# A change to a kernel

A Trainium2 kernel in raw Bass. Each change is traced through the code before it is run; then its result is given, and at the end why.

## The inputs

From the reference program:

~~~python
kernel_name = 'mk_gnn_resnorm_d2_gnn_r32_5162a4'
~~~

The reference program's inputs, by name, type and shape:

~~~text
x: float32 [50000, 128]
src: int32 [25000]
dst: int32 [25000]
edge_attr_128: float32 [25000, 128]
L0_gnn_Wl0: float32 [128, 128]
L0_gnn_bl0: float32 [128]
L0_gnn_Wr0: float32 [128, 128]
L0_gnn_Wl1: float32 [128, 128]
L0_gnn_bl1: float32 [128]
L0_gnn_Wr1: float32 [128, 128]
L0_gnn_Wl2: float32 [128, 128]
L0_gnn_bl2: float32 [128]
L0_gnn_Wr2: float32 [128, 128]
L1_gnn_Wq: float32 [128, 128]
L1_gnn_Wk: float32 [128, 128]
L1_gnn_Wv: float32 [128, 128]
L1_gnn_Wek: float32 [128, 128]
L1_gnn_Wev: float32 [128, 128]
L1_gnn_W_exp: float32 [8, 8]
L1_gnn_W_out: float32 [128, 128]
~~~

## The kernel

This version passes the check below. Parts that the changes do not touch are left out, as marked.

~~~python
from contextlib import ExitStack
import concourse.bass as bass
from concourse import mybir
F32 = mybir.dt.float32
I32 = mybir.dt.int32
BF16 = mybir.dt.bfloat16
ALU = mybir.AluOpType
ACT = mybir.ActivationFunctionType
P = 128
TPC = 4
CH = P * TPC
U = 8
BLOCK = 4
MARKS = 8
MARK_TILES = 200
LAG = 6
LINE = 256
SORT = P * LINE
LOGN = SORT.bit_length() - 1
EPS = 1e-5
RESET = -1e38
FAR = float(1 << 20)
class At:
    def __init__(self, phase, j, u, last=False, per=U):
        self.phase, self.j, self.u, self.last, self.per = phase, j, u, last, per
    def index(self):
        return self.j * self.per + self.u
    def slot(self, n):
        return self.u % n
    def use(self, n):
        return self.j * (self.per // n) + self.u // n
    def ahead(self, k):
        return At(self.phase, self.j, self.u + k, per=self.per)
    def later(self, phase, chunks):
        return At(phase, self.j, self.u + chunks, self.last)
    def item(self, n, i):
        return At(self.phase, self.j, self.u * n + i, self.last and i == n - 1, self.per * n)
    def chunk(self, n):
        return At(self.phase, self.j, self.u // n, self.last, self.per // n)
class Signal:
    def __init__(self, semaphore, name, buffers, by, phases, credit=None):
        self.n = buffers if by % 16 == 0 else 1
        self.sems = [semaphore(f"{name}{i}") for i in range(self.n)]
        self.buffers, self.by, self.phases = buffers, by, phases
        self.credit = (1 if self.n > 1 else 3 * U) if credit is None else credit
    def _had(self, phase, slot, whole):
        had = 0
        for name, chunks in self.phases:
            if name == phase and not whole:
                break
            had += -(-(chunks - slot) // self.n)
            if name == phase:
                break
        return had
    def of(self, c):
        return self.sems[c.slot(self.n)]
    def after(self, c, ago=0):
        assert ago % self.n == 0
        return (c.use(self.n) + (self._had(c.phase, c.slot(self.n), False) + 1 - ago // self.n + self.credit)) * self.by
    def free(self, c):
        return self.after(c, self.buffers)
    def earlier(self, eng, c, chunks):
        for slot in range(self.n):
            had = self._had(c.phase, slot, False) + -(-(chunks - 1 - slot) // self.n)
            eng.wait_ge(self.sems[slot], (had + self.credit) * self.by)
    def end(self, eng, phase):
        for slot in range(self.n):
            eng.wait_ge(self.sems[slot], (self._had(phase, slot, True) + self.credit) * self.by)
def run(eng, phase, stages, count, to_end=True, middle=None):
    stages = [(*one, count)[:3] for one in stages]
    whole = min(chunks - 1 - lead for lead, _, chunks in stages) // U
    def single(s):
        for lead, f, chunks in stages:
            if 0 <= s + lead < chunks:
                f(At(phase, (s + lead) // U, (s + lead) % U, to_end and s + lead == chunks - 1))
# ... lines 76 to 85 left out
def take(ap, start, n):
    return ap[start:start + n] if isinstance(start, int) else ap[bass.ds(start, n)]
def take_cols(ap, start, n):
    return ap[:, start:start + n] if isinstance(start, int) else ap[:, bass.ds(start, n)]
def by_tile(ap):
    return ap.rearrange("p (t d) -> p t d", t=TPC)
def gnn_kernel(nc, x, src, dst, ea, Wl0, bl0, Wr0, Wl1, bl1, Wr1, Wl2, bl2, Wr2,
               Wq, Wk, Wv, Wek, Wev, Wexp, Wout, out):
    N, D = x.shape
    E = src.shape[0]
    H = Wexp.shape[0]
    HD = D // H
    NC = -(-E // CH)
    NN = -(-N // CH)
    EP = NC * CH
    HALF = N // 2
    MARK_ROWS = E // MARK_TILES
    WIDE = 256
    COLS = -(-(N + 1) // WIDE)
# ... lines 105 to 107 left out
    def dram(name, shape, dt=F32):
        return nc.dram_tensor(name, shape, dt, kind="Internal").ap()
# ... lines 110 to 116 left out
    with ExitStack() as ctx:
        def sb(name, shape, dt=F32):
            return ctx.enter_context(nc.sbuf_tensor(name, shape, dt))
        def sem(name):
            return ctx.enter_context(nc.semaphore(name))
        bank = [ctx.enter_context(nc.psum_tensor(f"bank{i}", [P, CH], F32)) for i in range(8)]
# ... lines 123 to 136 left out
        hsrc = sb("hsrc", [P, EP])
        carved = [0]
        def part(shape, dt=F32):
            n = 1
            for k in shape:
                n *= k
            ap = hsrc[:, carved[0]:carved[0] + n]
            carved[0] += n
            names = " ".join("abcd"[:len(shape)])
            if len(shape) > 1:
                ap = ap.rearrange(f"p ({names}) -> p {names}", **dict(zip("abcd", shape[:-1])))
            return ap if dt == F32 else ap.bitcast(dt)
# ... lines 149 to 152 left out
        V = [part([2, LINE]) for _ in range(2)]
# ... lines 154 to 175 left out
        XN = sb("XN", [P, U, TPC, D])
        XN_flat = XN[:, :, :, :].rearrange("p s t d -> p (s t d)")
        xn_used = [0]
        def spare(shape, dt=F32):
            n = 1
            for k in shape:
                n *= k
            words = n if dt != BF16 else -(-n // 2)
            ap = XN_flat[:, xn_used[0]:xn_used[0] + words]
            xn_used[0] += words
            ap = ap if dt == F32 else ap.bitcast(dt)
            names = " ".join("abcd"[:len(shape)])
            return ap.rearrange(f"p ({names}) -> p {names}", **dict(zip("abcd", shape[:-1]))) if len(shape) > 1 else ap
# ... lines 189 to 192 left out
        high_src = spare([LINE])
        node_table = spare([2, 2, COLS], BF16)
        assert xn_used[0] <= U * CH
        GX = sb("GX", [P, U, TPC, D])
# ... lines 197 to 200 left out
        flag = sb("flag", [P, 4, CH], BF16)
        h0, h1, h2 = (sb(f"h{i}", [P, 2, CH]) for i in range(3))
        seg = sb("seg", [P, 2, CH])
# ... lines 204 to 206 left out
        marks_sum = head[0][:, 0:2 * (COLS + 1)].rearrange("p (a n) -> p a n", a=2)
# ... lines 208 to 211 left out
        marks_r = head[2][:, 2 * COLS:3 * COLS + 1]
        last_row, above, corner = (res[:, 0, i, :] for i in range(3))
# ... lines 214 to 223 left out
        PL = part([U, 3, TPC, D])
        carved[0] = 0
        GP = part([U, TPC, D])
        GD = part([U, TPC, D])
# ... lines 228 to 241 left out
        W_FILES = [Wl0, Wr0, Wl1, Wr1, Wl2, Wr2, Wv, Wout, Wq, Wk, Wek, Wev]
        T_L, T_R, T_V, T_OUT, T_NOUT = (0, 2, 4), (1, 3, 5), 6, 7, 8
        V_SRC_A, V_DST_A, V_PUT_A, V_ID_B, V_SRC_B, V_PUT_B, V_HIGH_B, V_INV, V_HIGH_A = range(9)
        VALUE_BANK = (5, 0, 1, 2, 3, 4, 0, 1, 5)
        VALUE_AFTER = (0, 0, 0, 0, 0, 0, 2, 3, 1)
        CONST = 10
# ... lines 248 to 253 left out
        dve_step = sem("dve_step")
# ... lines 255 to 270 left out
        marks_in = sem("marks_in")
        marks_turned = sem("marks_turned")
        table_ready = sem("table_ready")
        low_made = sem("low_made")
# ... lines 275 to 279 left out
        def signal(name, buffers, by, phases, credit=None):
            signals.append(Signal(sem, name, buffers, by, phases, credit))
            return signals[-1]
        LOOK = [("mean0", NC), ("dst", NC)]
# ... lines 284 to 286 left out
        MEANS = [(f"mean{i}", NC) for i in range(3)]
        CHAIN = [("dense", NN), ("dst", NC)]
        NODES = [("dense", NN), ("attend", NN)]
        NORM = [("dense", NN), ("dst", NC), ("attend", 3 * NC)]
        DST, ATT, REST = [("dst", NC)], [("attend", NC)], [("rest", NC)]
        ATT2, ATT3 = [("attend", 2 * NC)], [("attend", 3 * NC)]
        POOLED = [*MEANS, ("dst", NC)]
        idx_ready = signal("idx_ready", U, 1, POOLED + ATT)
        put_ready = signal("put_ready", U, 1, DST + REST)
        gathered = signal("gathered", U, 64, MEANS + DST + ATT, 0)
        m_turned = signal("m_turned", 2, 1, MEANS)
        m_h = signal("m_h", 2, 1, MEANS)
        m_seg = signal("m_seg", 2, 1, MEANS)
        m_prod = signal("m_prod", 2, 1, MEANS)
        m_scaled = signal("m_scaled", 2, 1, MEANS)
# ... lines 302 to 336 left out
        def norm_slot(c):
            return c.slot(3 if c.phase == "attend" else 2)
        def norm_rows(c):
            return by_tile(bank[6 if c.u % 3 else 7][:, :]) if c.phase == "attend" else res[:, norm_slot(c), :, :]
        def normed_by(c):
            if c.phase != "attend":
                return n_done, c, 2
            if c.u % 3 == 0:
                return n_done, c.chunk(3), 1
            return n_node, c.chunk(3).item(2, c.u % 3 - 1), 2
        def wait_normed(eng, c):
            sig, what, _ = normed_by(c)
            eng.wait_ge(sig.of(what), sig.after(what))
        def wait_norm_slot(eng, c):
            sig, what, ago = normed_by(c)
            eng.wait_ge(sig.of(what), sig.after(what, ago))
        def hold(eng, name):
            eng.sem_inc(held[name], 1)
        def file_rows(table, rows, c):
            return take(table, rows - CH if c.last else c.index() * CH, CH).rearrange("(q t) d -> q t d", t=TPC)
        def sorted_rows(table, c):
            return take(table, c.index() * CH, CH).rearrange("(t q) d -> q t d", q=P)
        def on_all(row, c):
            return take(row, c.index() * CH, CH).rearrange("(a n) -> a n", a=1).to_broadcast([P, CH])
        def first(f):
            return lambda c: f(At("dense", c.j, c.u))
        def second(f):
            return lambda c: f(c.later("dense", NC))
        plan = []
# ... lines 366 to 376 left out
        def _(sp):
# ... lines 378 to 417 left out
            def low_load(c):
                sp.wait_ge(look_hot.of(c), look_hot.after(c, 2))
                hold(sp, "sp")
                sp.dma_start(low_all[:, c.slot(2), :], on_all(low_row[c.phase == "dst"], c)).then_inc(low_in.of(c), 16)
            def x_load(c):
                sp.wait_ge(added.of(c), added.after(c, U))
                hold(sp, "sp")
                sp.dma_start(XN[:, c.slot(U), :, :], file_rows(x, N, c)).then_inc(x_in.of(c), 16)
            def x_store(c):
                if c.last:
                    x_out.earlier(sp, c, NN)
                sp.wait_ge(n_done.of(c), n_done.after(c))
                hold(sp, "sp")
                sp.dma_start(file_rows(xp, N, c), normed[:, c.slot(4), :, :]).then_inc(x_out.of(c), 16)
            def flag_load(c):
                sig = m_seg if c.phase != "attend" else a_step1
                sp.wait_ge(sig.of(c), sig.after(c, 4))
                hold(sp, "sp")
                sp.dma_start(flag[:, c.slot(4), :], on_all(reset_row if c.phase == "attend" else same_row, c)).then_inc(flag_in.of(c), 16)
            def prod_store(c):
                sp.wait_ge(m_scaled.of(c), m_scaled.after(c))
                hold(sp, "sp")
                sp.dma_start(sorted_rows(prod_table[int(c.phase[-1])], c), prod[:, c.slot(4), :, :]).then_inc(m_stored.of(c), 16)
            run(sp, "mean0", [(LAG + 3, flag_load), (2, low_load), (LAG, prod_store)], NC)
            look_done.end(sp, "mean0")
            run(sp, "mean1", [(6, flag_load), (8, first(x_load)), (1, prod_store), (0, first(x_store))], NC)
# ... lines 444 to 446 left out
            def pl_load(c):
                sp.wait_ge(u2_done.of(c), u2_done.after(c, U))
                hold(sp, "sp")
                sp.wait_ge(added.of(c), added.after(c, U))
                hold(sp, "sp")
                for i in range(3):
                    sp.dma_start(PL[:, c.slot(U), i, :, :], sorted_rows(prod_table[i], c)).then_inc(pl_in.of(c), 16)
# ... lines 454 to 456 left out
            def node_load(half):
                def f(c):
                    node = c.item(2, half)
                    sp.wait_ge(f_turned.of(node), f_turned.after(node, U))
                    sp.dma_start(XN[:, node.slot(U), :, :], file_rows(xp, N, node)).then_inc(x_in.of(node), 16)
                return f
            def att_store(i):
                def f(c):
                    item = c.item(3, i)
                    if item.last:
                        x_out.earlier(sp, item, 3 * NC)
                    wait_normed(sp, item)
                    to = sorted_rows(attended, c) if i == 0 else file_rows(out, N, c.item(2, i - 1))
                    sp.dma_start(to, normed[:, item.slot(4), :, :]).then_inc(x_out.of(item), 16)
                return f
# ... lines 472 to 474 left out
            def rest_load(c):
                sp.wait_ge(put_free.of(c), put_free.after(c, U))
                hold(sp, "sp")
                sp.dma_start(XN[:, c.slot(U), :, :], sorted_rows(attended, c)).then_inc(x_in.of(c), 16)
# ... lines 479 to 482 left out
        def _(pool):
# ... lines 484 to 488 left out
            pool.iota(pos[:, :], pattern=[[1, LINE]], base=0, channel_multiplier=LINE).then_inc(pool_const, 1)
            pool.iota(step_i[:, :], pattern=[[1, WIDE]], base=0, channel_multiplier=0).then_inc(pool_const, 1)
            pool.iota(row_i[:, :], pattern=[[128, 2]], base=0, channel_multiplier=1).then_inc(pool_const, 1)
            for to in (last_row, corner):
# ... lines 493 to 501 left out
            def stage(c, signal_, *copies):
                first, count = c.slot(U), BLOCK if not isinstance(c.j, int) else min(BLOCK, NC - c.index())
                for to, cols in copies:
                    last = pool.tensor_copy(to[:, first:first + BLOCK, :].rearrange("p c t -> p (c t)"),
                                            take_cols(cols, c.index() * TPC, BLOCK * TPC))
                last.then_inc(signal_.of(c), count)
            def block_of(f):
                return lambda c: f(c) if c.u % BLOCK == 0 else None
            def gather(buf, table, idx, c, sig):
                for t in range(TPC):
                    pool.indirect_dma_start(buf[:, c.slot(U), t, :], None, table,
                                            bass.IndirectOffsetOnAxis(ap=idx[:, c.slot(U), t:t + 1], axis=0)).then_inc(sig.of(c), 16)
            pool.wait_ge(value_kept, 1)
            def mean_stage(c):
                end = c.ahead(BLOCK - 1)
                pool.wait_ge(m_turned.of(end), m_turned.after(end, U))
                if c.phase == "mean1":
                    more = BLOCK - 1 if not isinstance(c.j, int) else min(BLOCK, NC - c.index()) - 1
                    pool.wait_ge(look_done.of(c), look_done.after(At("mean0", c.j, c.u + more)))
                stage(c, idx_ready, (idx_a, col_i[:, V_SRC_A, :] if c.phase == "mean0" else lookup[:, :]))
            def mean_gather(c):
                pool.wait_ge(idx_ready.of(c), idx_ready.after(c))
                pool.wait_ge(m_turned.of(c), m_turned.after(c, U))
                hold(pool, "pool")
                gather(GX, x if c.phase == "mean0" else prod_table[int(c.phase[-1]) - 1], idx_a, c, gathered)
# ... lines 527 to 531 left out
            def dst_stage(c):
                end = c.ahead(BLOCK - 1)
                pool.wait_ge(t_done.of(end), t_done.after(end, U))
                hold(pool, "pool")
                stage(c, idx_ready, (idx_a, col_i[:, V_DST_A, :]))
            def dst_gather(c):
                pool.wait_ge(idx_ready.of(c), idx_ready.after(c))
                pool.wait_ge(added.of(c), added.after(c, U))
                hold(pool, "pool")
                gather(GX, x, idx_a, c, gathered)
            def put_stage(c):
                stage(c, put_ready, (idx_b, col_i[:, V_PUT_A if c.phase == "dst" else V_PUT_B, :]))
# ... lines 544 to 559 left out
            def settle(c):
                pool.wait_ge(put_done.of(c), put_done.after(c))
                hold(pool, "pool")
                pool.sem_inc(put_free.of(c), 1)
# ... lines 564 to 568 left out
            def rows_used(c):
                item = c.item(3, 2)
                pool.wait_ge(a_turned.of(item), a_turned.after(item, 3 * U))
            def att_stage(c):
                rows_used(c.ahead(BLOCK - 1))
                hold(pool, "pool")
                stage(c, idx_ready, (idx_c, col_i[:, V_SRC_B, :]), (idx_a, col_i[:, V_ID_B, :]), (idx_d, lookup))
            def att_gather(c):
                pool.wait_ge(idx_ready.of(c), idx_ready.after(c))
                rows_used(c)
                hold(pool, "pool")
                gather(GX, ea, idx_a, c, ea_got)
                gather(GP, xp, idx_c, c, gathered)
                gather(GD, xp, idx_d, c, dst_got)
# ... lines 583 to 587 left out
        def _(pe):
            def turn_in(dst, src):
                return pe.transpose(dst, src, ident[0:src.shape[0], 0:src.shape[0]])
# ... lines 591 to 595 left out
            def mark(n):
                for f in range(marked[0], min(marked[0] + n, MARK_TILES)):
                    pe.wait_ge(mark_made, f + 1)
                    for half in range(2):
                        last = pe.matmul(bank[6 + half][:, 0:COLS], mark_a[0:MARK_ROWS, f % MARKS, half * P:(half + 1) * P],
                                         mark_b[0:MARK_ROWS, f % MARKS, 0:COLS], start=f == 0, stop=f == MARK_TILES - 1)
                    last.then_inc(mark_used, 1)
                marked[0] = min(marked[0] + n, MARK_TILES)
# ... lines 604 to 617 left out
            def value_turn(i):
                if VALUE_AFTER[i]:
                    pe.wait_ge(value_kept, VALUE_AFTER[i])
                for a in range(2):
                    last = turn_in(bank[VALUE_BANK[i]][:, a * P:(a + 1) * P], value[:, i, a * P:(a + 1) * P])
                last.then_inc(value_turned, 1)
            pe.wait_ge(value_ready, 1)
            value_turn(V_SRC_A)
            pe.wait_ge(w_ready, 1)
            pe.matmul(bank[4][:, 0:D], wt[:, T_V, :], wraw[:, W_OUT, :], start=True, stop=True).then_inc(vo_done, 1)
            pe.wait_ge(carry_made, 1)
            for i in range(2):
# ... lines 630 to 636 left out
            pe.wait_ge(cols_ready, 1)
            def rows_turned(rows, c):
                pe.wait_ge(t_kept.of(c), t_kept.after(c, 1))
                for t in range(TPC):
                    last = turn_in(bank[0][:, t * P:(t + 1) * P], rows[:, c.slot(U), t, 0:D])
                last.then_inc(t_done.of(c), 1)
            def chain_t(c):
                if c.phase == "dst":
                    pe.wait_ge(gathered.of(c), gathered.after(c))
                    rows_turned(GX, c)
                else:
                    pe.wait_ge(x_in.of(c), x_in.after(c))
                    rows_turned(XN, c)
            def layer(i, c, psum, before, kept_before, done, kept):
                pe.wait_ge(kept_before.of(c), kept_before.after(c))
                pe.wait_ge(kept.of(c), kept.after(c, 1))
                dst_phase = c.phase == "dst"
                last = pe.matmul(psum[:, :], wt[:, T_R[i], :], before[:, c.slot(2), :], start=True, stop=not dst_phase)
                if dst_phase:
                    pe.wait_ge(pl_in.of(c), pl_in.after(c))
                    for t in range(TPC):
                        last = pe.matmul(psum[:, t * P:(t + 1) * P], PL[:, c.slot(U), i, t, :], ident[:, :],
                                         start=False, stop=t == TPC - 1)
                last.then_inc(done.of(c), 1)
            def chain_1(c):
                layer(0, c, bank[1], h0, t_kept, u1_done, u1_kept)
            def chain_2(c):
                layer(1, c, bank[2], h1, u1_kept, u2_done, u2_kept)
            def chain_y(c):
                pe.wait_ge(u2_kept.of(c), u2_kept.after(c))
                pe.wait_ge(added.of(c), added.free(c))
                y = bank[6 + c.slot(2)]
                pe.matmul(y[:, :], ones3[:, :], b2row[:, :, :].rearrange("k t d -> k (t d)"), start=True, stop=False)
                for t in range(TPC):
                    last = pe.matmul(y[:, t * P:(t + 1) * P], h2[:, c.slot(2), t * P:(t + 1) * P], wt[:, T_R[2], :],
                                     start=False, stop=t == TPC - 1)
                last.then_inc(y_done.of(c), 1)
            def mean_turn(c):
                pe.wait_ge(gathered.of(c), gathered.after(c))
                pe.wait_ge(m_h.of(c), m_h.after(c, 1))
                psum = bank[5]
                if c.phase == "mean0":
                    for t in range(TPC):
                        last = turn_in(psum[:, t * P:(t + 1) * P], GX[:, c.slot(U), t, 0:D])
                else:
                    i = int(c.phase[-1]) - 1
                    pe.matmul(psum[:, :], wt[:, T_R[i], :], take_cols(hsrc, c.index() * CH, CH), start=True, stop=False)
                    for t in range(TPC):
                        last = pe.matmul(psum[:, t * P:(t + 1) * P], GX[:, c.slot(U), t, 0:D], ident[:, :],
                                         start=False, stop=t == TPC - 1)
                last.then_inc(m_turned.of(c), 1)
            def mean_prod(c):
                pe.wait_ge(m_seg.of(c), m_seg.after(c))
                pe.wait_ge(m_scaled.of(c), m_scaled.free(c))
                for t in range(TPC):
                    last = pe.matmul(bank[3 + c.slot(2)][:, t * P:(t + 1) * P], seg[:, c.slot(2), t * P:(t + 1) * P],
                                     wt[:, T_L[int(c.phase[-1])], :], start=True, stop=True)
                last.then_inc(m_prod.of(c), 1)
            def table_sums():
                pe.wait_ge(marks_in, 1)
                pe.matmul(bank[2][:, 0:COLS + 1], last_row[:, :], marks_sum[:, 1, :], start=True, stop=True).then_inc(marks_turned, 1)
                pe.wait_ge(marks_in, 2)
                pe.matmul(bank[0][:, 0:COLS], above[:, :], marks_g[:, 0, :], start=True, stop=True)
                pe.matmul(bank[1][:, 0:COLS], above[:, :], marks_g[:, 1, :], start=True, stop=False)
                pe.matmul(bank[1][:, 0:COLS], corner[:, :], marks_g[:, 0, :], start=False, stop=True).then_inc(marks_turned, 1)
                pe.wait_ge(table_ready, 1)
            def look_banks(c):
                return ((0, 1), (2, 6))[c.slot(2)] if c.phase == "mean0" else (3, 4)
            def look_up(c):
                pe.wait_ge(look_hot.of(c), look_hot.after(c))
                pe.wait_ge(look_done.of(c), look_done.after(c, 2 if c.phase == "mean0" else 1))
                if c.phase == "mean0":
                    pairs = [(hot[:, c.slot(2), a, :], node_table[:, a, b, :]) for a in range(2) for b in range(2)]
                else:
                    pairs = [(hot[:, c.slot(2), 0, :], dst_table[:, b, :]) for b in range(2)]
                width = COLS if c.phase == "mean0" else WIDE
                for t in range(TPC):
                    to = bank[look_banks(c)[t // 2]][:, t % 2 * width:(t % 2 + 1) * width]
                    for k, (rows, table) in enumerate(pairs):
                        last = pe.matmul(to, rows[:, t * P:(t + 1) * P], table, start=k == 0, stop=k == len(pairs) - 1)
                last.then_inc(look_sum.of(c), 1)
            for i in range(3):
                if i == 0:
                    run(pe, "mean0", [(LAG + 1, mean_turn), (0, look_up), (LAG, mean_prod)], NC, middle=table_sums)
                    look_done.end(pe, "mean0")
                else:
                    dense = first if i == 1 else second
                    run(pe, f"mean{i}", [(1, mean_prod), (3, mean_turn), (4, dense(chain_t)), (3, dense(chain_1)),
                                         (2, dense(chain_2)), (1, dense(chain_y))], NC)
                m_h.end(pe, f"mean{i}")
            m_scaled.end(pe, "mean2")
            run(pe, "dst", [(9, look_up), (4, chain_t), (3, chain_1), (2, chain_2), (1, chain_y)], NC)
            added.end(pe, "dst")
            look_done.end(pe, "dst")
            def att_turn(i):
                rows, sig = ((GX, ea_got), (GP, gathered), (GD, dst_got))[i]
                def f(c):
                    item = c.item(3, i)
                    pe.wait_ge(sig.of(c), sig.after(c))
                    pe.wait_ge(a_kept.of(item), a_kept.free(item))
                    for t in range(TPC):
                        last = turn_in(bank[0][:, t * P:(t + 1) * P], rows[:, c.slot(U), t, 0:D])
                    last.then_inc(a_turned.of(item), 1)
                return f
            def node_turn(half):
                def f(c):
                    node = c.item(2, half)
                    pe.wait_ge(x_in.of(node), x_in.after(node))
                    pe.wait_ge(f_kept.of(node), f_kept.free(node))
                    for t in range(TPC):
                        last = turn_in(bank[1][:, t * P:(t + 1) * P], XN[:, node.slot(U), t, :])
                    last.then_inc(f_turned.of(node), 1)
                return f
            def att_qkv(c):
                s, kept = c.slot(2), c.item(3, 2)
                pe.wait_ge(a_kept.of(kept), a_kept.after(kept))
                pe.wait_ge(a_qk.of(c), a_qk.free(c))
                pe.matmul(bank[2][:, :], wraw[:, W_Q, :], src_t[:, c.slot(4), :], start=True, stop=True)
                pe.matmul(bank[3][:, :], wraw[:, W_K, :], h2[:, s, :], start=True, stop=False)
                pe.matmul(bank[3][:, :], wraw[:, W_EK, :], h0[:, s, :], start=False, stop=True).then_inc(a_qk_psum.of(c), 1)
                pe.wait_ge(a_v.of(c), a_v.free(c))
                pe.matmul(bank[4][:, :], wraw[:, W_V, :], h2[:, s, :], start=True, stop=False)
                pe.matmul(bank[4][:, :], wraw[:, W_EV, :], h0[:, s, :], start=False, stop=True).then_inc(a_v_psum.of(c), 1)
            def att_logit(c):
                pe.wait_ge(a_qk.of(c), a_qk.after(c))
                pe.wait_ge(a_num.of(c), a_num.after(c, 1))
                pe.matmul(bank[5][:, :], wexp_rep[:, :, :].rearrange("p h d -> p (h d)"), qk[:, :],
                          start=True, stop=True).then_inc(a_logit.of(c), 1)
            def att_y(c):
                item = c.item(3, 0)
                y = bank[7]
                pe.wait_ge(a_agg.of(c), a_agg.after(c))
                pe.wait_ge(n_done.of(c), n_done.after(c, 1))
                for t in range(TPC):
                    pe.matmul(y[:, t * P:(t + 1) * P], src_t[:, c.slot(4), t * P:(t + 1) * P], wt[:, T_OUT, :], start=True, stop=False)
                    last = pe.matmul(y[:, t * P:(t + 1) * P], agg[:, c.slot(2), t * P:(t + 1) * P], wt[:, T_NOUT, :],
                                     start=False, stop=True)
                last.then_inc(y_done.of(item), 1)
            def node_y(half):
                def f(c):
                    item, node = c.item(3, 1 + half), c.item(2, half)
                    pe.wait_ge(f_kept.of(node), f_kept.after(node))
                    pe.wait_ge(n_node.of(node), n_node.after(node, 1))
                    for t in range(TPC):
                        last = pe.matmul(bank[6][:, t * P:(t + 1) * P],
                                         node_t[:, node.slot(4), t * P:(t + 1) * P], wt[:, T_OUT, :], start=True, stop=True)
                    last.then_inc(y_done.of(item), 1)
                return f
# ... lines 785 to 787 left out
        def _(act):
# ... lines 789 to 792 left out
            for f in range(MARK_TILES):
                if f >= MARKS:
                    act.wait_ge(mark_used, f - MARKS + 1)
                act.activation(mark_a[0:MARK_ROWS, f % MARKS, :], count[0:MARK_ROWS, :], ACT.Sign, bias=mark_bias[0:MARK_ROWS, 0, f:f + 1])
                act.activation(mark_b[0:MARK_ROWS, f % MARKS, 0:COLS], count[0:MARK_ROWS, 0:COLS], ACT.Sign,
                               bias=mark_bias[0:MARK_ROWS, 1, f:f + 1]).then_inc(mark_made, 1)
            act.wait_ge(cols_ready, 1)
            act.wait_ge(rows_out, 64)
            def keep_t(c):
                act.wait_ge(t_done.of(c), t_done.after(c))
                act.wait_ge(u1_done.of(c), u1_done.free(c))
                act.activation(h0[:, c.slot(2), :], bank[0][:, :], ACT.Copy).then_inc(t_kept.of(c), 1)
            def keep_1(c):
                act.wait_ge(u1_done.of(c), u1_done.after(c))
                act.wait_ge(u2_done.of(c), u2_done.free(c))
                act.activation(h1[:, c.slot(2), :], bank[1][:, :], ACT.Relu, bias=bcol[:, 0:1]).then_inc(u1_kept.of(c), 1)
            def keep_2(c):
                act.wait_ge(u2_done.of(c), u2_done.after(c))
                act.wait_ge(y_done.of(c), y_done.free(c))
                act.activation(h2[:, c.slot(2), :], bank[2][:, :], ACT.Relu, bias=bcol[:, 1:2]).then_inc(u2_kept.of(c), 1)
            def inverse_root(c):
                s = norm_slot(c)
                act.wait_ge(n_aggr.of(c), n_aggr.after(c))
                act.activation(logv[:, s, :], mv[:, s, :, 1], ACT.Ln, bias=eps[:, 0:1]).then_inc(n_log.of(c), 1)
                act.wait_ge(n_log.of(c), n_log.after(c))
                wait_norm_slot(act, c)
                act.activation(rstd[:, s, :], logv[:, s, :], ACT.Exp, scale=-0.5).then_inc(n_rstd.of(c), 1)
            def mean_keep(c):
                act.wait_ge(m_turned.of(c), m_turned.after(c))
                i = int(c.phase[-1])
                h = take_cols(hsrc, c.index() * CH, CH)
                if i == 0:
                    act.activation(h, bank[5][:, :], ACT.Copy).then_inc(m_h.of(c), 1)
                else:
                    act.activation(h, bank[5][:, :], ACT.Relu, bias=bcol[:, i - 1:i]).then_inc(m_h.of(c), 1)
            for i in range(3):
                if i:
                    m_seg.end(act, f"mean{i - 1}")
                if i == 0:
                    run(act, "mean0", [(0, mean_keep)], NC)
                else:
                    dense = first if i == 1 else second
                    run(act, f"mean{i}", [(3, mean_keep), (4, dense(keep_t)), (3, dense(keep_1)),
                                          (2, dense(keep_2)), (1, dense(inverse_root))], NC)
            run(act, "dst", [(4, keep_t), (3, keep_1), (2, keep_2), (1, inverse_root)], NC)
            y_done.end(act, "dst")
            def att_keep(i):
                def f(c):
                    item, y = c.item(3, i), c.item(3, 0)
                    act.wait_ge(a_turned.of(item), a_turned.after(item))
                    if i == 1:
                        act.wait_ge(y_done.of(y), y_done.after(y, 12))
                        to = src_t[:, c.slot(4), :]
                    else:
                        act.wait_ge(a_v_psum.of(c), a_v_psum.after(c, 2))
                        to = (h2 if i else h0)[:, c.slot(2), :]
                    act.activation(to, bank[0][:, :], ACT.Copy).then_inc(a_kept.of(item), 1)
                return f
            def node_keep(half):
                def f(c):
                    item, node = c.item(3, 1 + half), c.item(2, half)
                    act.wait_ge(f_turned.of(node), f_turned.after(node))
                    act.wait_ge(y_done.of(item), y_done.after(item, 6))
                    act.activation(node_t[:, node.slot(4), :], bank[1][:, :], ACT.Copy).then_inc(f_kept.of(node), 1)
                return f
            def att_k(c):
                act.wait_ge(a_qk_psum.of(c), a_qk_psum.after(c))
                act.wait_ge(a_qk.of(c), a_qk.free(c))
                act.activation(k_sb[:, :], bank[3][:, :], ACT.Copy).then_inc(a_k.of(c), 1)
            def att_v(c):
                act.wait_ge(a_v_psum.of(c), a_v_psum.after(c))
                act.wait_ge(a_wv.of(c), a_wv.after(c, 2))
                act.activation(v_sb[:, c.slot(2), :], bank[4][:, :], ACT.Copy).then_inc(a_v.of(c), 1)
            def att_exp(c):
                act.wait_ge(a_dmax.of(c), a_dmax.after(c))
                act.wait_ge(a_num.of(c), a_num.after(c, 1))
                act.activation(decay[:, :], dmax[:, :], ACT.Exp)
                act.activation(weight[:, :], weight[:, :], ACT.Exp).then_inc(a_exp.of(c), 1)
            def att_reciprocal(c):
                act.wait_ge(a_den.of(c), a_den.after(c))
                act.wait_ge(a_agg.of(c), a_agg.after(c, 1))
                act.activation(qr[:, :], den[:, c.slot(2), :], ACT.Ln).then_inc(a_rlog.of(c), 1)
                act.wait_ge(a_rlog.of(c), a_rlog.after(c))
                act.activation(qr[:, :], qr[:, :], ACT.Exp, scale=-1.0).then_inc(a_rden.of(c), 1)
            def root(i):
                return lambda c: inverse_root(c.item(3, i))
            def node_norm(half):
                def f(c):
                    item, node = c.item(3, 1 + half), c.item(2, half)
                    s = norm_slot(item)
                    act.wait_ge(n_shift.of(node), n_shift.after(node))
                    act.wait_ge(x_out.of(item), x_out.free(item))
                    for t in range(TPC):
                        last = act.activation(normed[:, item.slot(4), t, :], norm_rows(item)[:, t, :], ACT.Identity,
                                              bias=shift[:, s, t:t + 1], scale=rstd[:, s, t:t + 1])
                    last.then_inc(n_node.of(node), 1)
                return f
# ... lines 890 to 893 left out
        def _(dve):
            done = [0]
            def link(ins):
                done[0] += 1
                ins.then_inc(dve_step, 1)
                dve.wait_ge(dve_step, done[0])
# ... lines 900 to 903 left out
            link(dve.memset(carry_row[:, :, :], 0.0))
            link(dve.memset(seg[:, :, :], 0.0))
            link(dve.memset(lookup[:, :], 0))
            w = [one[:, :] for one in work]
# ... lines 908 to 971 left out
            def keep(i):
                dve.wait_ge(value_turned, i + 1)
                to = col_i[:, i, :] if i < 6 else high_src[:, :] if i == V_HIGH_A else col_f[:, i - 6, :]
                dve.tensor_copy(to.rearrange("q (p a) -> q a p", a=2), bank[VALUE_BANK[i]][:, 0:LINE].rearrange("q (a p) -> q a p", a=2))\
                   .then_inc(value_kept, 1)
                dve.wait_ge(value_kept, i + 1)
# ... lines 978 to 1055 left out
            dve.memset(work[5][:, 0:1], 0.0).then_inc(cols_ready, 1)
            def add(rows, c):
                s = norm_slot(c)
                y = by_tile(bank[6 + c.slot(2)][:, :])
                dve.wait_ge(y_done.of(c), y_done.after(c))
                wait_norm_slot(dve, c)
                if c.phase == "dst":
                    dve.tensor_tensor(res[:, s, :, :], y, rows, ALU.add).then_inc(added0.of(c), 1)
                    dve.wait_ge(added0.of(c), added0.after(c))
                    dve.wait_ge(pl_in.of(c), pl_in.after(c))
                    dve.tensor_tensor(res[:, s, :, :], res[:, s, :, :], PL[:, c.slot(U), 2, :, :], ALU.add).then_inc(added.of(c), 1)
                else:
                    dve.tensor_tensor(res[:, s, :, :], y, rows, ALU.add).then_inc(added.of(c), 1)
                dve.wait_ge(added.of(c), added.after(c))
                measure(c)
            def measure(c):
                s, rows = norm_slot(c), norm_rows(c)
                for t in range(TPC):
                    last = dve.bn_stats(stats[:, s, t, :], rows[:, t, :])
                last.then_inc(n_stats.of(c), 1)
                dve.wait_ge(n_stats.of(c), n_stats.after(c))
                hold(dve, "dve")
                for t in range(TPC):
                    last = dve.bn_aggr(mv[:, s, t, :], stats[:, s, t, :])
                last.then_inc(n_aggr.of(c), 1)
            def norm(c):
                s, (sig, what, _) = norm_slot(c), normed_by(c)
                dve.wait_ge(n_rstd.of(c), n_rstd.after(c))
                if c.phase == "dst":
                    dve.wait_ge(put_free.of(c), put_free.free(c))
                else:
                    dve.wait_ge(x_out.of(c), x_out.free(c))
                for t in range(TPC):
                    last = dve.tensor_scalar(normed[:, c.slot(4), t, :], norm_rows(c)[:, t, :], mv[:, s, t, 0:1],
                                             rstd[:, s, t:t + 1], ALU.subtract, ALU.mult)
                last.then_inc(sig.of(what), 1)
            def add_x(c):
                add(XN[:, c.slot(U), :, :], c)
            def add_gathered(c):
                add(GX[:, c.slot(U), :, 0:D], c)
            def mean_seg(c):
                dve.wait_ge(m_h.of(c), m_h.after(c))
                dve.wait_ge(flag_in.of(c), flag_in.after(c))
                dve.wait_ge(m_prod.of(c), m_prod.free(c))
                before = c.ahead(-1)
                dve.wait_ge(m_seg.of(before), m_seg.after(before))
                dve.tensor_tensor_scan(seg[:, c.slot(2), :], flag[:, c.slot(4), :], take_cols(hsrc, c.index() * CH, CH),
                                       seg[:, before.slot(2), CH - 1:CH], ALU.mult, ALU.add).then_inc(m_seg.of(c), 1)
            def mean_scale(c):
                dve.wait_ge(m_prod.of(c), m_prod.after(c))
                dve.wait_ge(m_stored.of(c), m_stored.free(c))
                inv = take_cols(col_f[:, 1, :], c.index() * TPC, TPC).rearrange("p (t a) -> p t a", a=1).to_broadcast([P, TPC, D])
                dve.tensor_tensor(prod[:, c.slot(4), :, :], by_tile(bank[3 + c.slot(2)][:, :]), inv, ALU.mult)\
                   .then_inc(m_scaled.of(c), 1)
            def make_table():
                dve.wait_ge(mark_used, MARK_TILES)
                for a in range(2):
                    link(dve.tensor_copy(marks_sum[:, a, 1:COLS + 1], bank[6 + a][:, 0:COLS]))
                    link(dve.tensor_scalar(marks_sum[:, a, 0:1], bank[6 + a][:, COLS - 1:COLS], -1.0, None, ALU.mult))
                dve.memset(pick_f[:, 0, 0:1], 0.0).then_inc(marks_in, 1)
                dve.wait_ge(marks_turned, 1)
                link(dve.tensor_copy(marks_r[:, :], bank[2][:, 0:COLS + 1]))
                for a in range(2):
                    link(dve.tensor_tensor(marks_w[:, a, :], marks_sum[:, a, :], marks_r[:, :], ALU.add))
                    link(dve.tensor_tensor(marks_g[:, a, :], marks_w[:, a, 1:COLS + 1], marks_w[:, a, 0:COLS], ALU.subtract))
                    link(dve.tensor_scalar(marks_g[:, a, :], marks_g[:, a, :], 0.25, None, ALU.mult))
                dve.memset(pick_f[:, 0, 1:2], 0.0).then_inc(marks_in, 1)
                link(dve.tensor_scalar(marks_r[:, :], marks_r[:, :], 0.5, float(E) / 2 - 1 - EP, ALU.mult, ALU.add))
                dve.wait_ge(marks_turned, 2)
                for a in range(2):
                    link(dve.tensor_scalar(marks_c[:, a, :], bank[a][:, 0:COLS], 1.0, None, ALU.min))
                    link(dve.tensor_tensor(marks_g[:, a, :], marks_g[:, a, :], marks_r[:, 0:COLS], ALU.add))
                    link(dve.tensor_tensor(marks_g[:, a, :], marks_g[:, a, :], marks_c[:, a, :], ALU.mult))
                    link(dve.tensor_scalar(marks_t[:, a, :], marks_g[:, a, :], float(EP), None, ALU.add))
                    part_i = marks_c[:, a, :].bitcast(I32)
                    link(dve.tensor_scalar(part_i, marks_t[:, a, :], 8, 8, ALU.logical_shift_right, ALU.logical_shift_left))
                    link(dve.tensor_copy(node_table[:, a, 0, :], part_i))
                    link(dve.tensor_scalar(part_i, marks_t[:, a, :], WIDE - 1, None, ALU.bitwise_and))
                    link(dve.tensor_copy(node_table[:, a, 1, :], part_i))
                dve.memset(pick_f[:, 0, 0:1], 0.0).then_inc(table_ready, 1)
            def look_hot_rows(c):
                s = c.slot(2)
                dve.wait_ge(low_in.of(c), low_in.after(c))
                dve.wait_ge(look_sum.of(c), look_sum.after(c, 2))
                for a in range(2 if c.phase == "mean0" else 1):
                    last = dve.tensor_scalar(hot[:, s, a, :], low_all[:, s, :], low_bias[:, a:a + 1], None, ALU.is_equal)
                last.then_inc(look_hot.of(c), 1)
            def look_take(c):
                s = c.slot(2)
                banks, width, high = ((((0, 1), (2, 6))[s], COLS, high_src[:, :]) if c.phase == "mean0"
                                      else ((3, 4), WIDE, col_f[:, 0, :]))
                dve.wait_ge(look_sum.of(c), look_sum.after(c))
                for t in range(TPC):
                    last = dve.scalar_tensor_tensor(picked[:, t, 0:width], count[:, 0:width],
                                                    take_cols(high, c.index() * TPC + t, 1),
                                                    bank[banks[t // 2]][:, t % 2 * width:(t % 2 + 1) * width],
                                                    ALU.is_equal, ALU.mult, accum_out=pick_f[:, s, t:t + 1])
                last.then_inc(look_pick.of(c), 1)
                dve.wait_ge(look_pick.of(c), look_pick.after(c))
                hold(dve, "dve")
                dve.tensor_copy(take_cols(lookup, c.index() * TPC, TPC), pick_f[:, s, :]).then_inc(look_done.of(c), 1)
            for i in range(3):
                if i == 0:
                    run(dve, "mean0", [(LAG + 1, mean_seg), (LAG, mean_scale), (1, look_hot_rows), (0, look_take)], NC,
                        middle=make_table)
                else:
# ... lines 1162 to 1168 left out
            def att_qk(c):
                dve.wait_ge(a_k.of(c), a_k.after(c))
                dve.wait_ge(a_logit.of(c), a_logit.free(c))
                dve.tensor_tensor(qk[:, :], bank[2][:, :], k_sb[:, :], ALU.mult).then_inc(a_qk.of(c), 1)
            def att_max(c):
                s, before = c.slot(2), c.ahead(-1)
                top, prev = runmax[:, s, 1:CH + 1], runmax[:, s, 0:CH]
                reset, logit = flag[:, c.slot(4), :], bank[5][:, :]
                dve.wait_ge(a_max.of(before), a_max.after(before))
                dve.tensor_copy(runmax[:, s, 0:1], runmax[:, before.slot(2), CH:CH + 1]).then_inc(a_carry.of(c), 1)
# ... lines 1179 to 1188 left out
            def att_sums(c):
                s, before = c.slot(2), c.ahead(-1)
                dve.wait_ge(a_exp.of(c), a_exp.after(c))
                dve.wait_ge(a_den.of(before), a_den.after(before))
                dve.tensor_tensor_scan(den[:, s, :], decay[:, :], weight[:, :], den[:, before.slot(2), CH - 1:CH],
                                       ALU.mult, ALU.add).then_inc(a_den.of(c), 1)
                dve.wait_ge(a_v.of(c), a_v.after(c))
                dve.tensor_tensor(weight[:, :], weight[:, :], v_sb[:, s, :], ALU.mult).then_inc(a_wv.of(c), 1)
                dve.wait_ge(a_wv.of(c), a_wv.after(c))
                dve.wait_ge(a_num.of(before), a_num.after(before))
                dve.tensor_tensor_scan(num[:, s, :], decay[:, :], weight[:, :], num[:, before.slot(2), CH - 1:CH],
                                       ALU.mult, ALU.add).then_inc(a_num.of(c), 1)
            def att_agg(c):
                s, item = c.slot(2), c.item(3, 0)
                dve.wait_ge(a_rden.of(c), a_rden.after(c))
                dve.wait_ge(a_num.of(c), a_num.after(c))
                dve.wait_ge(y_done.of(item), y_done.after(item, 6))
                dve.tensor_tensor(agg[:, s, :], num[:, s, :], qr[:, :], ALU.mult).then_inc(a_agg.of(c), 1)
            def att_measure(i):
                def f(c):
                    item = c.item(3, i)
                    dve.wait_ge(y_done.of(item), y_done.after(item))
                    wait_norm_slot(dve, item)
                    measure(item)
                return f
            def att_norm(c):
                norm(c.item(3, 0))
            def node_shift(half):
                def f(c):
                    item, node = c.item(3, 1 + half), c.item(2, half)
                    s = norm_slot(item)
                    dve.wait_ge(n_rstd.of(item), n_rstd.after(item))
                    dve.scalar_tensor_tensor(shift[:, s, :], mv[:, s, :, 0], -1.0, rstd[:, s, :], ALU.mult, ALU.mult)\
                       .then_inc(n_shift.of(node), 1)
                return f
# ... lines 1224 to 1226 left out
_INS = ["x", "src", "dst", "edge_attr_128", "L0_gnn_Wl0", "L0_gnn_bl0", "L0_gnn_Wr0", "L0_gnn_Wl1", "L0_gnn_bl1",
        "L0_gnn_Wr1", "L0_gnn_Wl2", "L0_gnn_bl2", "L0_gnn_Wr2", "L1_gnn_Wq", "L1_gnn_Wk", "L1_gnn_Wv", "L1_gnn_Wek",
        "L1_gnn_Wev", "L1_gnn_W_exp", "L1_gnn_W_out"]
def kernel(**inputs):
# ... lines 1231 to 1236 left out
    for name in _INS:
        a = _np.ascontiguousarray(inputs[name])
        arrays[f"in_{name}_dram"] = a
        args.append(nc.dram_tensor(f"in_{name}_dram", a.shape, _mybir.dt.from_np(a.dtype), kind="ExternalInput").ap())
    x = arrays["in_x_dram"]
    args.append(nc.dram_tensor("out_0_dram", x.shape, _mybir.dt.from_np(x.dtype), kind="ExternalOutput").ap())
# ... lines 1243 to 1246 left out
~~~

## The check

Each version is built for the chip and then run in the instruction-level simulator with its race detector on. The run must end, and the outputs must be finite and agree with the reference within bounds. A version can fail by a data race, a semaphore race, a deadlock, NaN or inf, wrong values, a read of memory that it has not written, or a refusal by the build. The simulator fills memory that was never written with NaN and refuses most reads of bytes that still belong to an earlier tile.

## Change 1, to the kernel above

~~~diff
--- before.py
+++ after.py
@@ -350,6 +350,8 @@
         def wait_norm_slot(eng, c):
             sig, what, ago = normed_by(c)
             eng.wait_ge(sig.of(what), sig.after(what, ago))
+        def turn_bank(c):
+            return (5, 7)[c.slot(2)]
         def hold(eng, name):
             eng.sem_inc(held[name], 1)
         def file_rows(table, rows, c):
@@ -673,8 +675,13 @@
                 last.then_inc(y_done.of(c), 1)
             def mean_turn(c):
                 pe.wait_ge(gathered.of(c), gathered.after(c))
-                pe.wait_ge(m_h.of(c), m_h.after(c, 1))
-                psum = bank[5]
+                if c.phase == "mean0":
+                    pe.wait_ge(m_h.of(c), m_h.after(c, 2))
+                    pe.wait_ge(m_seg.of(c), m_seg.after(c, 2))
+                    psum = bank[turn_bank(c)]
+                else:
+                    pe.wait_ge(m_h.of(c), m_h.after(c, 1))
+                    psum = bank[5]
                 if c.phase == "mean0":
                     for t in range(TPC):
                         last = turn_in(psum[:, t * P:(t + 1) * P], GX[:, c.slot(U), t, 0:D])
@@ -818,11 +825,14 @@
                 wait_norm_slot(act, c)
                 act.activation(rstd[:, s, :], logv[:, s, :], ACT.Exp, scale=-0.5).then_inc(n_rstd.of(c), 1)
             def mean_keep(c):
-                act.wait_ge(m_turned.of(c), m_turned.after(c))
                 i = int(c.phase[-1])
+                if i == 0:
+                    act.wait_ge(m_seg.of(c), m_seg.after(c))
+                else:
+                    act.wait_ge(m_turned.of(c), m_turned.after(c))
                 h = take_cols(hsrc, c.index() * CH, CH)
                 if i == 0:
-                    act.activation(h, bank[5][:, :], ACT.Copy).then_inc(m_h.of(c), 1)
+                    act.activation(h, bank[turn_bank(c)][:, :], ACT.Copy).then_inc(m_h.of(c), 1)
                 else:
                     act.activation(h, bank[5][:, :], ACT.Relu, bias=bcol[:, i - 1:i]).then_inc(m_h.of(c), 1)
             for i in range(3):
@@ -1094,12 +1104,17 @@
             def add_gathered(c):
                 add(GX[:, c.slot(U), :, 0:D], c)
             def mean_seg(c):
-                dve.wait_ge(m_h.of(c), m_h.after(c))
+                if c.phase == "mean0":
+                    dve.wait_ge(m_turned.of(c), m_turned.after(c))
+                    rows = bank[turn_bank(c)][:, :]
+                else:
+                    dve.wait_ge(m_h.of(c), m_h.after(c))
+                    rows = take_cols(hsrc, c.index() * CH, CH)
                 dve.wait_ge(flag_in.of(c), flag_in.after(c))
                 dve.wait_ge(m_prod.of(c), m_prod.free(c))
                 before = c.ahead(-1)
                 dve.wait_ge(m_seg.of(before), m_seg.after(before))
-                dve.tensor_tensor_scan(seg[:, c.slot(2), :], flag[:, c.slot(4), :], take_cols(hsrc, c.index() * CH, CH),
+                dve.tensor_tensor_scan(seg[:, c.slot(2), :], flag[:, c.slot(4), :], rows,
                                        seg[:, before.slot(2), CH - 1:CH], ALU.mult, ALU.add).then_inc(m_seg.of(c), 1)
             def mean_scale(c):
                 dve.wait_ge(m_prod.of(c), m_prod.after(c))
~~~

### Trace

1. The diff, hunk by hunk.
   - Helper: `turn_bank(c)` returns 5 for even chunks and 7 for odd ones.
   - PE `mean_turn`: in mean0 it waits `m_h.after(c, 2)` and `m_seg.after(c, 2)`, then transposes four [128,128] tiles into bank 5 or 7. mean1 and mean2 keep bank 5 and `m_h.after(c, 1)`.
   - ACT `mean_keep`: in mean0 it waits `m_seg(c)` instead of `m_turned(c)`, and copies the turn bank to `hsrc`.
   - DVE `mean_seg`: in mean0 it waits `m_turned(c)` instead of `m_h(c)`, and scans straight from PSUM.

2. Semaphore values. `m_h`, `m_seg` and `m_turned` are built with by=1, so n=1 and credit is 3*U = 24. For mean0 chunk c, `after(c)` is c+25 and `after(c, 2)` is c+23. Chunks 0 and 1 wait for 23 and 24, which the credit covers if it is posted at start; that posting is not printed, but the signals' `free` waits use the same credit. Chunk 2 waits 25, which is `m_h(0)` and `m_seg(0)`. Apart from the credit, each semaphore has one incrementing engine, in chunk order, so no wait here is met by a foreign increment.

3. Can the new waits form a cycle?
   - PE at step s issues `mean_turn(s+7)`, `look_up(s)`, `mean_prod(s+6)`.
   - `mean_turn(s+7)` needs seg and keep of s+5.
   - `mean_seg(s+5)` needs `m_turned(s+5)` and `m_prod(s+3)`, both issued on PE earlier.
   - `mean_keep(s+5)` then needs only `m_seg(s+5)`.
   - First trip: turn 0, seg 0, keep 0. Chunk 7 needs chunk 5. No loop closes back on itself.

4. Turn bank reuse within mean0. `mean_turn(2)` writes bank 5 after `m_seg(0)` (DVE read) and `m_h(0)` (ACT read). The ACT read of a chunk follows the DVE read through `m_seg`. While PE writes 7 for chunk 1, DVE and ACT read 5 for chunk 0. Those are different banks, which the Trainium skill's PSUM page permits at the same time.

5. Operand legality. The scan now has data1 in PSUM, fp32, [128,512]. flag is bf16 in SBUF and the initial value is an SBUF column. That is one PSUM tensor input, within the limit of one. The two remaining SBUF operands start at partition 0.

6. The `hsrc` hand-off. DVE no longer reads `hsrc` in mean0. The next reader is PE in mean1, through `take_cols(hsrc, ...)`. Before it stands `m_h.end(pe, "mean0")`, so every ACT write is complete.

7. Leaving mean0. `chain_y` in mean1 writes bank 7 for slot 1. The same `m_h.end` has passed, and the last `m_h` follows the last `m_seg`, so both readers are finished. mean1's bank 5 is covered too.

8. Who else owns bank 7 during mean0? `look_banks` takes (0,1) and (2,6), `mean_prod` takes 3 and 4, and `table_sums` takes 2, 0 and 1. The mark matmuls write `bank[6 + half][:, 0:COLS]`, so half 1 is bank 7. Its reader is `make_table`: `link(dve.tensor_copy(marks_sum[:, a, 1:COLS + 1], bank[6 + a][:, 0:COLS]))`, where a=1 reads bank 7, followed by `bank[6 + a][:, COLS - 1:COLS]`. The question is whether an odd `mean_turn` comes before that read.

9. PE side. No mark call is printed after `pe.wait_ge(cols_ready, 1)`, so the 200 mark tiles are issued before the mean0 run. The run has leads 7, 0 and 6 with `middle=table_sums`. The exact place of `middle` sits in the left-out part of `run`. Its name, the lead of LAG+1 given to the mean stages against 0 for look-up, and `table_sums` avoiding banks 3, 4 and 5 point to a place after the lead-in steps s=-7..-1 and before s=0. On that placement PE has issued `mean_turn(0..6)`. Chunks 1, 3 and 5 went to bank 7, each transpose overwriting 128 columns, 512 in all. Columns 0:COLS of the mark sums are gone.

10. DVE side. Its lead-in runs `mean_seg(0..6)`, then `make_table`. `mean_seg(1)` waits `m_turned(1)`, so DVE has already observed bank 7 being overwritten before it reaches `make_table`. The wait `mark_used >= MARK_TILES` does not preserve the contents. The loss is therefore certain, and it is ordered: `mean_turn(5)` is before the read through `m_turned(5)`, and `mean_turn(7)` is after `table_ready`. There is no PE write race to report.

11. Is there another unordered access there? `mean_keep(5)` on ACT reads bank 7 after `m_seg(5)`, and nothing on DVE waits `m_h(5)` before `make_table` reads bank 7. The Trainium skill counts ACT and DVE reads of one bank and quadrant as a collision if simultaneous. Between them DVE performs `mean_scale(4)`, `mean_seg(6)`, `mean_scale(5)`, a hot row and the bank 6 copies, so an overlap is possible in principle but unlikely. Both are reads of the same bytes, so ordinary race rules have no write to object to.

12. What the overwritten bytes do. `marks_sum[:, 1, :]` now holds transposed x features, finite and of both signs. `marks_r` takes a feature row in place of a count. `marks_g` becomes differences times 0.25, and the `above` matmul takes such noise in. `marks_c` is `min(bank, 1.0)`, bounded above but not below, so it can be several units or tens negative. Then t = (about E/2 - 1 - EP) * c + EP. With c = 1 this stays near E/2, but with c = -3 it is about 2.5*EP.

13. Where it is consumed. t is split into `node_table`, picked by `look_take` into `lookup`, and staged by `mean_stage` in mean1 as `idx_a`. `gather(GX, prod_table[0], idx_a, ...)` follows. The product table's `sorted_rows` are stored for NC*CH = EP rows, so 2.5*EP lies past it. The printed gather carries no bounds argument. That access comes before any output comparison. If the simulator tolerated such indices, the same error would end as wrong finite values.

14. Weighing. The banks, counts and operand rules of the double buffer itself hold. Bank 7 is not free, however, since it holds the second half of the mark sums until `make_table`. This rests on `middle` coming after the lead-in; if it came first, the version would be sound. The forecast is failure, met first as an out-of-range gather index in mean1, with wrong values next and a bank conflict report less likely.

Verdict before the run: it reads memory that it has not written, or goes out of bounds (chance of passing: 10 in 100).

### Result

The version failed with a data race.

~~~text
PsumBankConflict: PSUM bank conflict (core 0): DVE READ(bank7) and the earlier Activation READ(bank7) both use PSUM bank 7, partitions 0-31, and nothing orders them: the earlier instruction is Activation instruction #406 and engine DVE is only synchronized with Activation instructions through #405.
Prior Instruction I-11029 : ACT Activation out=[dt.float32@hsrc_set:R[Activation_tmp_11027][[25088, 128], [1, 512]]] in=[dt.float32@bank7_set:[[512, 128], [1, 512]], 0, 1, 0] func=ActivationFunctionType.Copy  update:S[m_h0]++1
Current Instruction I-14052 : DVE TensorCopy wait:S[dve_step]>=119 out=[dt.float32@h0_set+198:[[1024, 128], [1, 196]]] in=[dt.float32@bank7_set:[[512, 128], [1, 196]]]  update:S[dve_step]++1
~~~

## Trying a fix

Steps 8 to 11 found this. Step 11 names the reported pair: I-11029, `mean_keep` from bank 7 (Activation #406), against I-14052, `make_table`'s bank 7 copy (DVE knows ACT through #405). Repair: chunks 0 to LAG use bank 5, one-chunk waits; ACT's `run` needs PE's lead to tell them apart.

~~~diff
--- before.py
+++ after.py
@@ -352,5 +352,7 @@
             eng.wait_ge(sig.of(what), sig.after(what, ago))
         def turn_bank(c):
-            return (5, 7)[c.slot(2)]
+            return 5 if turn_early(c) else (5, 7)[c.slot(2)]
+        def turn_early(c):
+            return isinstance(c.j, int) and c.index() <= LAG
         def hold(eng, name):
             eng.sem_inc(held[name], 1)
@@ -677,6 +679,7 @@
                 pe.wait_ge(gathered.of(c), gathered.after(c))
                 if c.phase == "mean0":
-                    pe.wait_ge(m_h.of(c), m_h.after(c, 2))
-                    pe.wait_ge(m_seg.of(c), m_seg.after(c, 2))
+                    ago = 1 if turn_early(c) else 2
+                    pe.wait_ge(m_h.of(c), m_h.after(c, ago))
+                    pe.wait_ge(m_seg.of(c), m_seg.after(c, ago))
                     psum = bank[turn_bank(c)]
                 else:
@@ -840,5 +843,5 @@
                     m_seg.end(act, f"mean{i - 1}")
                 if i == 0:
-                    run(act, "mean0", [(0, mean_keep)], NC)
+                    run(act, "mean0", [(LAG + 1, mean_keep)], NC)
                 else:
                     dense = first if i == 1 else second
~~~

Bank 7 first receives chunk 7, which PE issues after `table_ready`, so the mark sums survive and ACT cannot read bank 7 beside `make_table`. Chunk 8 waits for chunk 6, the last early user of bank 5. The risk is the left-out body of `run`: likely it issues lead-in chunks with an integer `j` and keeps later ones at 7 or more. The printed `single` and equal leads favour this; a hidden second race is the lesser risk. Chance of passing: 86 in 100.

The patched version passed the check.

The pass agrees with keeping the transposes out of bank 7 until `table_ready`; the patched version was not run on a chip. It cures the fault. Chunks 0 to 6 give up the double buffer and share bank 5, while later chunks alternate. That the integer test of `turn_early` and ACT's new lead pick the same chunks on PE, ACT and DVE, and that `middle` runs between chunks 6 and 7 of the mean stages, rests on the left-out body of `run`, a guess that the pass supports. No hunk was tested alone.

## Why change 1 failed

The rule is in the Trainium skill's PSUM page: two engines on one bank and quadrant must be ordered, reads included. Before the change ACT did not read bank 7 in mean0, and the transposes stayed in bank 5. The change also takes `mean_seg`'s wait on `m_h` away in mean0. DVE then knows ACT only through `m_turned(6)`, before which PE waited for `m_h(4)`, so `mean_keep(5)` is left unordered.

The fault matters on a chip too: if the reads overlap, error 1004 and wrong data follow by that page. Apart from that, with `middle` after the lead-in, by the code the transposes overwrite the mark sums; the run stopped before this could show in a result.

The trace in hindsight. Step 11 had the reported pair and rightly saw that nothing on DVE waits for `m_h(5)`. It then closed on timing ("unlikely") and on "no write to object to". The result reports the PSUM bank conflict as a data race, and the PSUM page counts ACT read against DVE read, so the missing edge alone was enough. An order has to come from a wait, not from the DVE work that lies between.

Steps 8 to 10 found the same root, bank 7 still owned by the mark sums. The overwriting they describe is a second fault. By the code the patched version lacks it, because the first transposes into bank 7 are those of chunk 7, after `table_ready`.

Steps 12 and 13, the out-of-range gather in mean1, were not reached. They come after the reported copy in `make_table`, so step 14 ranked the faults wrongly: the unordered bank reads are met first.

To carry over. When a change makes another engine read or write a PSUM bank, list every other engine that touches the same quadrants of that bank in the same phase and in the code around it. Require that waits order each pair, directly or through a third engine, read against read included. When a wait is dropped, recount how far the remaining waits still order the two engines.
